# Attention phase: reordered per-head schedule on the tensor, vector, scalar and GPSIMD queues

A Trainium2 kernel in raw Bass, reviewed for correctness before it was run.

## The reference

~~~python
import numpy as np
import jax
import jax.numpy as jnp
def _softmax(x, axis=-1):
    return jax.nn.softmax(x, axis=axis)
def _gelu(x):
    return jax.nn.gelu(x, approximate=True)
def _silu(x):
    return jax.nn.silu(x)
def _sigmoid(x):
    return jax.nn.sigmoid(x)
def _layernorm(x, axis=-1, eps=1e-05):
    m = jnp.mean(x, axis=axis, keepdims=True)
    v = jnp.var(x, axis=axis, keepdims=True)
    return (x - m) / jnp.sqrt(v + eps)
def _scatter_add(tgt, idx, src, axis=0):
    return tgt.at[idx].add(src)
def _segment_sum(src, seg, n):
    return jax.ops.segment_sum(src, seg, n)
kernel_name = 'mk_adaln_d1_jaxref_r4_e1bc7a'
def setup_inputs(seed: int=0):
    np.random.seed(seed)
    _w = jnp.asarray
    def _L0_attn_setup():
        import jax, jax.numpy as jnp
        import numpy as np
        B, S, HID = (4, 256, 256)
        H, D = (16, 64)
        NEG_INF = -10000000000.0
        def rope_alternate(inputs, position, min_timescale=1.0, max_timescale=10000.0):
            d = inputs.shape[-1]
            half = d // 2
            fraction = 2.0 * jnp.arange(half, dtype=jnp.float32) / d
            timescale = min_timescale * (max_timescale / min_timescale) ** fraction
            sinusoid = position[:, :, None, None] / timescale
            sin, cos = (jnp.sin(sinusoid), jnp.cos(sinusoid))
            first, second = jnp.split(inputs, 2, axis=-1)
            return jnp.concatenate([(first * cos - second * sin).astype(inputs.dtype), (second * cos + first * sin).astype(inputs.dtype)], axis=-1)
        key = jax.random.key(seed)
        k1, k2, k3 = jax.random.split(key, 3)
        x = jax.random.normal(k1, (B, S, HID), dtype=jnp.float32)
        wqkv = jax.random.normal(k2, (HID, 3 * H * D), dtype=jnp.float32) * (1.0 / np.sqrt(HID))
        wo = jax.random.normal(k3, (H * D, HID), dtype=jnp.float32) * (1.0 / np.sqrt(H * D))
        return {'x': x, 'wqkv': wqkv, 'wo': wo}
    _L0_attn_in = _L0_attn_setup()
    def _L0_ffn_setup():
        import jax, jax.numpy as jnp
        import numpy as np
        NUM_EXPERTS = 8
        HIDDEN = 256
        FFN = 1024
        BATCH = 2
        SEQ = 512
        key = jax.random.key(seed)
        k_x, k_g, k_u, k_d = jax.random.split(key, 4)
        scale_in = 1.0 / np.sqrt(HIDDEN)
        scale_mid = 1.0 / np.sqrt(FFN)
        return {'hidden_states': jax.random.normal(k_x, (BATCH, SEQ, HIDDEN), dtype=jnp.float32), 'Wg': jax.random.normal(k_g, (NUM_EXPERTS, HIDDEN, FFN), dtype=jnp.float32) * scale_in, 'Wu': jax.random.normal(k_u, (NUM_EXPERTS, HIDDEN, FFN), dtype=jnp.float32) * scale_in, 'Wd': jax.random.normal(k_d, (NUM_EXPERTS, FFN, HIDDEN), dtype=jnp.float32) * scale_mid}
    _L0_ffn_in = _L0_ffn_setup()
    _L0_c = _w((lambda *s: np.random.randn(*s).astype(np.float32) * 0.05)(8, 256))
    _L0_wmod = _w((lambda *s: np.random.randn(*s).astype(np.float32) * 0.05)(256, 6 * 256) * 256 ** (-0.5))
    _d = {'L0_attn_x': _L0_attn_in['x'], 'L0_attn_wqkv': _L0_attn_in['wqkv'], 'L0_attn_wo': _L0_attn_in['wo'], 'L0_ffn_Wg': _L0_ffn_in['Wg'], 'L0_ffn_Wu': _L0_ffn_in['Wu'], 'L0_ffn_Wd': _L0_ffn_in['Wd'], 'L0_c': _L0_c, 'L0_wmod': _L0_wmod}
    _x0 = _d['L0_attn_x']
    _d['L0_attn_x'] = jax.random.normal(jax.random.fold_in(jax.random.key(seed), 1), (8, 512, 256), dtype=_x0.dtype)
    del _x0
    return _d
def reference(L0_attn_x, L0_attn_wqkv, L0_attn_wo, L0_ffn_Wg, L0_ffn_Wu, L0_ffn_Wd, L0_c, L0_wmod):
    def _L0_attn_ref(x, wqkv, wo):
        import jax, jax.numpy as jnp
        import numpy as np
        B, S, HID = (4, 256, 256)
        H, D = (16, 64)
        NEG_INF = -10000000000.0
        def rope_alternate(inputs, position, min_timescale=1.0, max_timescale=10000.0):
            d = inputs.shape[-1]
            half = d // 2
            fraction = 2.0 * jnp.arange(half, dtype=jnp.float32) / d
            timescale = min_timescale * (max_timescale / min_timescale) ** fraction
            sinusoid = position[:, :, None, None] / timescale
            sin, cos = (jnp.sin(sinusoid), jnp.cos(sinusoid))
            first, second = jnp.split(inputs, 2, axis=-1)
            return jnp.concatenate([(first * cos - second * sin).astype(inputs.dtype), (second * cos + first * sin).astype(inputs.dtype)], axis=-1)
        b, s, _ = x.shape
        qkv = jnp.einsum('bsh,hf->bsf', x, wqkv).reshape(b, s, 3, H, D)
        q, k, v = (qkv[:, :, 0], qkv[:, :, 1], qkv[:, :, 2])
        pos = jnp.broadcast_to(jnp.arange(s, dtype=jnp.float32)[None, :], (b, s))
        q = rope_alternate(q, pos)
        k = rope_alternate(k, pos)
        q = q / jnp.sqrt(jnp.float32(D)).astype(q.dtype)
        logits = jnp.einsum('bqhd,bkhd->bhqk', q, k)
        causal = jnp.where(jnp.tril(jnp.ones((s, s), dtype=bool))[None, None], 0.0, NEG_INF).astype(logits.dtype)
        probs = jax.nn.softmax(logits + causal, axis=-1)
        ctx = jnp.einsum('bhqk,bkhd->bqhd', probs, v).reshape(b, s, H * D)
        return jnp.einsum('bsf,fh->bsh', ctx, wo)
    def _L0_ffn_ref(hidden_states, Wg, Wu, Wd):
        import jax, jax.numpy as jnp
        import numpy as np
        NUM_EXPERTS = 8
        HIDDEN = 256
        FFN = 1024
        BATCH = 2
        SEQ = 512
        B, S, H = hidden_states.shape
        x = hidden_states.reshape(-1, H)
        def expert_step(acc, w):
            wg, wu, wd = w
            h = jax.nn.silu(x @ wg) * (x @ wu)
            return (acc + h @ wd, None)
        acc, _ = jax.lax.scan(expert_step, jnp.zeros_like(x), (Wg, Wu, Wd))
        return acc.reshape(B, S, H)
    x = L0_attn_x
    mod = (_silu(L0_c) @ L0_wmod).reshape(L0_c.shape[0], 6, 1, -1)
    sa, ca, ga, sb, cb, gb = (mod[:, 0], mod[:, 1], mod[:, 2], mod[:, 3], mod[:, 4], mod[:, 5])
    ga = (2 * (ga >= 0) - 1) * jnp.maximum(jnp.abs(ga), 0.25)
    gb = (2 * (gb >= 0) - 1) * jnp.maximum(jnp.abs(gb), 0.25)
    h = _layernorm(x, axis=-1) * (1 + ca) + sa
    x = x + ga * _L0_attn_ref(h, L0_attn_wqkv, L0_attn_wo)
    h = _layernorm(x, axis=-1) * (1 + cb) + sb
    x = x + gb * _L0_ffn_ref(h, L0_ffn_Wg, L0_ffn_Wu, L0_ffn_Wd)
    return x
_drawn_inputs = setup_inputs
def setup_inputs(seed=0):
    import zlib
    import numpy as np
    out = dict(_drawn_inputs(seed))
    spreads = {}
    factors = {}
    for name, (base, spread) in spreads.items():
        noise = np.random.default_rng([zlib.crc32(name.encode()), seed]).standard_normal(out[name].shape)
        drawn = base * np.exp(spread * noise) if base else spread * noise
        out[name] = jnp.asarray(drawn.astype(out[name].dtype))
    for name, factor in factors.items():
        out[name] = (out[name] * factor).astype(out[name].dtype)
    return out
~~~

## The kernel before

This version passed the check below.

Parts that the change does not touch are left out, as marked.

~~~python
import concourse.bass as bass
from concourse import mybir
from contextlib import ExitStack
F32 = mybir.dt.float32
F16 = mybir.dt.float16
I32 = mybir.dt.int32
ACT = mybir.ActivationFunctionType
ALU = mybir.AluOpType
AX = mybir.AxisListType
P = 128
B = 8
S = 512
C = 256
H = 16
D = 64
E = 8
F = 1024
KC = C // P
TT = S // P
G = 4
HG = H // G
CC = H * D // P
FC = F // P
EPS = 1e-5
TINY = 1e-30
EXPONENT = 0x7F800000
H_SCALE = 2.0 ** 13
W_SCALE = 2.0 ** 9
O_SCALE = 2.0 ** 14
QK_SHIFT = 2.0 ** -17
V_SHIFT = 2.0 ** -13
MAX_UNIT = 2.0 ** 15
LOGIT_SCALE = (1.0 / 8.0) / (H_SCALE * W_SCALE * QK_SHIFT) ** 2
ATTN_UNSCALE = 1.0 / (H_SCALE * W_SCALE * V_SHIFT * O_SCALE)
SILU_UNSCALE = 1.0 / (H_SCALE * W_SCALE)
MID_SHIFT = 2.0 ** -19
DOWN_UNSCALE = 1.0 / (H_SCALE * W_SCALE * MID_SHIFT * O_SCALE)
LOG_EXP_SET = 6
WOFF = [0, 512, 896, 1152]
PW = 1280
MASKED = -2.0 ** 15
def flat(ap):
    return ap.rearrange("p a n -> p (a n)")
def three_passes(nc, out, stationary, moving, first, last):
    s, m = stationary, moving
    nc.tensor.matmul(out, s[0], m[0], start=first, stop=False)
    nc.tensor.matmul(out, s[0], m[1], start=False, stop=False)
    return nc.tensor.matmul(out, s[1], m[0], start=False, stop=last)
# ... lines 49 to 58 left out
def adaln_block_kernel(nc, x, wqkv, wo, wg, wu, wd, cT, wmod, cosT, sinT, out, x1_dram, rows_dram):
    ctx = ExitStack()
    with ctx:
        def sb(stack, name, shape, dt=F32):
            return stack.enter_context(nc.sbuf_tensor(name, shape, dt))
        def sem(stack, name):
            return stack.enter_context(nc.semaphore(name))
        bank = [ctx.enter_context(nc.psum_tensor(f"bank{i}", [P, 512], F32)) for i in range(8)]
# ... lines 67 to 272 left out
        with ExitStack() as st:
# ... lines 274 to 302 left out
            Q, K, V = 0, 1, 2
            AHEAD = 5
            STACK = 4 * 16
            pair = (bank[6], bank[7])
            def ready(eng, s, n):
                if not isinstance(n, int) or n > 0:
                    eng.wait_ge(s, n)
            def turn(b, h):
                if isinstance(b, int) and b == 0:
                    return AHEAD + h - h // HG
                return AHEAD + 12 + 15 * (b - 1) + h
# ... lines 314 to 320 left out
            with nc.Block() as block:
                @block.sync
                def _(sp):
                    x_v = x.rearrange("(n p) c -> p n c", p=P)
                    x1_v = x1_dram.rearrange("(n p) c -> p n c", p=P)
                    def stack(b, n, what):
# ... lines 327 to 331 left out
                        for quad in range(4):
# ... lines 333 to 336 left out
                            else:
                                sp.dma_start(k_stack[to, n % 2], half[:, :, quad // 2]).then_inc(k_stacked, 16)
                    def batch(b, first):
                        stack(b, 1, K)
                        stack(b, 2, Q)
                        stack(b, 2, K)
                        stack(b, 3, Q)
                        stack(b, 3, K)
                        if not first:
                            sp.wait_ge(x1_done, 2 * b)
                            sp.dma_start(x1_v[:, bass.ds((b - 1) * TT, TT), :], x1_t[:]).then_inc(x1_stored, 16)
                        stack(b, 4, Q)
                        if not first:
                            sp.wait_ge(x1_stored, 16 * b)
                            sp.wait_ge(xhat_done, b)
# ... lines 352 to 361 left out
                    sp.dma_start(x1_v[:, (B - 1) * TT:B * TT, :], x1_t[:]).then_inc(x1_stored, 16)
                    sp.wait_ge(x1_stored, 16 * B)
                    sp.wait_ge(q_stacked, STACK * (G * B + 2))
                @block.tensor
                def _(pe):
                    def proj(b, n, what, t):
                        ready(pe, pair_free, t)
                        b, g = ((b + 1) % B, n - G) if n >= G else (b, n)
                        if what in (Q, K):
                            for half in range(2):
                                for k in range(KC):
                                    h = (flat(hT_hi[:, bass.ds(b, 1), k, :]), flat(hT_lo[:, bass.ds(b, 1), k, :]))
                                    cols = slice((2 * what + half) * P, (2 * what + half + 1) * P)
                                    w = (wqkv_hi[:, k, g, cols], wqkv_lo[:, k, g, cols])
                                    last = three_passes(nc, pair[half][:], w, h, k == 0, k == KC - 1)
                        else:
                            for tt in range(TT):
                                for k in range(KC):
                                    rows = slice(tt * P, (tt + 1) * P)
                                    h = (flat(hT_hi[:, bass.ds(b, 1), k, rows]), flat(hT_lo[:, bass.ds(b, 1), k, rows]))
                                    w = (wqkv_hi[:, k, g, 4 * P:], wqkv_lo[:, k, g, 4 * P:])
                                    last = three_passes(nc, pair[tt // 2][:, (tt % 2) * C:(tt % 2 + 1) * C], h, w,
                                                        k == 0, k == KC - 1)
                        last.then_inc(pair_full, 1)
                    def scores_qk(b, h, qt):
                        par, i = (h // HG) % 2, h % HG
                        if i == 0 and qt == 0:
                            pe.wait_ge(q_stacked, STACK * (G * b + h // HG + 1))
                            pe.wait_ge(k_stacked, STACK * (G * b + h // HG + 1))
                        ready(pe, max_done, TT * (H * b + h) + qt - 1)
                        nc.tensor.matmul(bank[qt % 2][:, 0:(qt + 1) * P], q_stack[:, par, i, 0, qt * P:(qt + 1) * P],
                                         k_stack[:, par, i, 0:(qt + 1) * P], start=True, stop=False)
                        nc.tensor.matmul(bank[qt % 2][:, qt * P:(qt + 1) * P], ident_unit[:], max_mask[:],
                                         start=False, stop=True).then_inc(s_full, 1)
                    def scores_kq(b, h, kt):
                        par, i = (h // HG) % 2, h % HG
                        hh = H * b + h
                        at = 2 * P if kt == 3 else 0
                        to = bank[2 + min(kt, 2)][:, at:at + S - kt * P]
                        rows = slice(kt * P, (kt + 1) * P)
                        if kt < 3:
                            ready(pe, exp_done, 3 * (hh - 1) + kt + 1)
                        if kt == 0:
                            pe.wait_ge(diag_done, hh + 1)
                        nc.tensor.matmul(to, k_stack[:, par, i, rows], q_stack[:, par, i, 0, kt * P:], start=True, stop=False)
                        nc.tensor.matmul(to, k_stack[:, par, i, rows], q_stack[:, par, i, 1, kt * P:], start=False, stop=False)
                        last = nc.tensor.matmul(to, ones15[:], neg_max[:, h % 2, kt * P:], start=False, stop=True)
                        if kt != 2:
                            last.then_inc(st_full, 1)
                    def context(b, h):
                        par, i = (h // HG) % 2, h % HG
                        hh = H * b + h
                        pe.wait_ge(plo_done, hh + 1)
                        if i == 0:
                            pe.wait_ge(v_lo_done, G * b + h // HG + 1)
                        ready(pe, ctx_done, hh)
                        for kt in range(TT):
                            cols = slice(WOFF[kt], WOFF[kt] + S - kt * P)
                            v = (v_hi[:, par, kt * HG + i, :], v_lo[:, par, kt * HG + i, :])
                            last = three_passes(nc, bank[5][:, kt * P:], v, (p_hi[:, h % 2, cols], p_lo[:, h % 2, cols]),
                                                kt == 0, kt == TT - 1)
                        last.then_inc(pv_full, 1)
                    def output(b, half, t):
                        pe.wait_ge(pair_free, t)
                        if half == 0:
                            pe.wait_ge(ctx_split, CC * b + CC)
                        for tt in (2 * half, 2 * half + 1):
                            for c in range(CC):
                                rows = slice(tt * P, (tt + 1) * P)
                                c_part = (flat(ctx_hi[:, bass.ds(b % 2, 1), c, rows]), flat(ctx_lo[:, bass.ds(b % 2, 1), c, rows]))
                                last = three_passes(nc, pair[half][:, (tt % 2) * C:(tt % 2 + 1) * C], c_part,
                                                    (wo_hi[:, c, :], wo_lo[:, c, :]), c == 0, c == CC - 1)
                        last.then_inc(pair_full, 1)
                    def transposes(b, t):
                        pe.wait_ge(xhat_done, b + 1)
                        pe.wait_ge(pair_free, t)
                        for k in range(KC):
                            for tt in range(TT):
                                last = nc.tensor.transpose(pair[k][:, tt * P:(tt + 1) * P], xhat[:, tt, k * P:(k + 1) * P], ident32[:])
                        last.then_inc(pair_full, 1)
                    def batch(b, first):
                        for h in range(H):
                            g = h // HG
                            if not first or h >= 2:
                                context(b, h - 2)
                            scores_qk(b, h + 1, 0)
                            scores_qk(b, h + 1, 1)
                            scores_kq(b, h, 0)
                            scores_qk(b, h + 1, 2)
                            scores_kq(b, h, 1)
                            scores_qk(b, h + 1, 3)
                            scores_kq(b, h, 2)
                            scores_kq(b, h, 3)
                            if h % HG < 3:
                                n, what = ((g + 1, V), (g + 2, Q), (g + 2, K))[h % HG]
                                proj(b, n, what, turn(b, h))
                            elif not first and g < 2:
                                output(b - 1, g, turn(b, h))
                            elif not first and g == 2:
                                transposes(b - 1, turn(b, h))
                    for t, (n, what) in enumerate(((0, Q), (0, K), (1, Q), (1, K), (0, V))):
                        proj(0, n, what, t)
                    for qt in range(TT):
                        scores_qk(0, 0, qt)
                    batch(0, True)
                    with pe.Fori(1, B) as b:
                        batch(b, False)
                    context(B, -2)
                    context(B, -1)
                    for half in range(2):
                        output(B - 1, half, turn(B, half))
                    transposes(B - 1, turn(B, 2))
                @block.vector
                def _(dve):
                    def maxima(b, h):
                        hh = H * b + h
                        for qt in range(TT):
                            dve.wait_ge(s_full, TT * hh + qt + 1)
                            nc.vector.tensor_reduce(row_max[:, h % 2, qt:qt + 1], bank[qt % 2][:, 0:(qt + 1) * P], AX.X,
                                                    ALU.max).then_inc(max_done, 1)
                        dve.wait_ge(max_done, TT * hh + TT)
                        for qt in range(TT):
                            last = nc.vector.tensor_scalar(neg_max[:, h % 2, qt * P:(qt + 1) * P], ident16[:],
                                                           row_max[:, h % 2, qt:qt + 1], -1.0 / MAX_UNIT, ALU.mult, ALU.mult)
                        last.then_inc(diag_done, 1)
                    def release_pair():
                        nc.vector.tensor_copy(spare[:, 0:2], ident16[:, 0:2]).then_inc(pair_free, 1)
                    def rotate(b, n, what, t):
                        r = rope_no(b, n, what)
                        dve.wait_ge(pair_full, t + 1)
                        ready(dve, rope_sum, r)
                        nc.vector.tensor_tensor(rot_part[:, 0, :], pair[0][:], cos_t[:], ALU.mult)
                        nc.vector.tensor_tensor(rot_part[:, 3, :], pair[0][:], sin_t[:], ALU.mult)
                        nc.vector.tensor_tensor(rot_part[:, 1, :], pair[1][:], sin_t[:], ALU.mult)
                        nc.vector.tensor_tensor(rot_part[:, 2, :], pair[1][:], cos_t[:], ALU.mult).then_inc(rope_mul, 1)
                        dve.wait_ge(rope_mul, r + 1)
                        release_pair()
                    def rotated_lo(b, n, what):
                        dve.wait_ge(rope_hi, rope_no(b, n, what) + 1)
                        nc.vector.tensor_tensor(qk_split[:, what, :, 1, :], rot[:], qk_split[:, what, :, 0, :],
                                                ALU.subtract).then_inc(rope_lo, 1)
                    def values_lo(b, n):
                        dve.wait_ge(v_hi_done, G * b + n + 1)
                        for half in range(2):
                            for eo in range(2):
                                to, of = (value_part(v, n % 2, half, eo) for v in (v_lo, v_hi))
                                last = nc.vector.scalar_tensor_tensor(to, value_source(half, eo), V_SHIFT, of, ALU.mult, ALU.subtract)
                        last.then_inc(v_lo_done, 1)
                        dve.wait_ge(v_lo_done, G * b + n + 1)
                        release_pair()
                    def finish_context(b, h):
                        hh = H * b + h
                        mine = slice(0, D) if h % 2 == 0 else slice(D, P)
                        dve.wait_ge(recip_done, hh + 1)
                        nc.vector.tensor_tensor(ctx32[mine, :], bank[5][mine, :], recip[mine, :], ALU.mult).then_inc(ctx_done, 1)
                        if h % 2 == 1:
                            of, c = (b, h // 2) if h >= 0 else (b - 1, h // 2 + CC)
                            hi, lo = (flat(z[:, bass.ds(of % 2, 1), c, :]) for z in (ctx_hi, ctx_lo))
                            n = CC * b + h // 2 + 1
                            dve.wait_ge(ctx_done, hh + 1)
                            nc.vector.tensor_copy(hi, ctx32[:]).then_inc(ctx_part, 1)
                            dve.wait_ge(ctx_part, n)
                            nc.vector.tensor_tensor(lo, ctx32[:], hi, ALU.subtract).then_inc(ctx_split, 1)
                    def residual(b, half, t):
                        tiles = slice(2 * half, 2 * half + 2)
                        scaled = flat(xhat[:, tiles, :])
                        dve.wait_ge(pair_full, t + 1)
                        if half == 0:
                            dve.wait_ge(x_loaded, 16 * b + 16)
                        for j in range(2):
                            last = nc.vector.tensor_tensor(xhat[:, 2 * half + j, :], pair[half][:, j * C:(j + 1) * C],
                                                           flat(gate_rows[:, bass.ds(b, 1), :]), ALU.mult)
                        last.then_inc(gated, 1)
                        dve.wait_ge(gated, 2 * b + half + 1)
                        nc.vector.tensor_tensor(flat(x1_t[:, tiles, :]), scaled, flat(x1_t[:, tiles, :]), ALU.add).then_inc(x1_done, 1)
                        release_pair()
                        dve.wait_ge(x1_done, 2 * b + half + 1)
                        for tt in (2 * half, 2 * half + 1):
                            last = nc.vector.bn_stats(stats[:, tt, :], x1_t[:, tt, :])
                        last.then_inc(bn_done, 1)
                    def statistics(b):
                        dve.wait_ge(v_ready, 2)
                        dve.wait_ge(bn_done, 2 * b + 2)
                        for tt in range(TT):
                            last = nc.vector.bn_aggr(mean_var[:, tt, :], stats[:, tt, :])
                        last.then_inc(agg_done, 1)
                        dve.wait_ge(agg_done, b + 1)
                        nc.vector.tensor_scalar(var_eps[:, 0:TT], mean_var[:, 0:TT, 1], EPS, None, ALU.add).then_inc(var_done, 1)
                    def normalise(b):
                        dve.wait_ge(rstd_done, b + 1)
                        for tt in range(TT):
                            last = nc.vector.tensor_scalar(xhat[:, tt, :], x1_t[:, tt, :], mean_var[:, tt, 0:1], rstd[:, tt:tt + 1],
                                                           ALU.subtract, ALU.mult)
                        last.then_inc(xhat_done, 1)
                    def modulate(b, t, rotations):
                        dve.wait_ge(pair_full, t + 1)
                        dve.wait_ge(rope_sum, rotations)
                        for k in range(KC):
                            normalise_chunk(nc, dve, norm_tiles, pair[k][:], 1, b, k, b * KC + k, h32_done, hhi_done, hlo_done)
                        release_pair()
                    def batch(b, first):
                        for h in range(H):
                            g = h // HG
                            maxima(b, h + 1)
                            if not first or h >= 2:
                                finish_context(b, h - 2)
                            if h % HG == 0:
                                rotated_lo(b, g + 1, K)
                                if not first and g in (1, 2):
                                    residual(b - 1, g - 1, turn(b, h - 1))
                                if not first and g == 3:
                                    modulate(b - 1, turn(b, h - 1), rope_no(b, g + 1, K) + 1)
                            elif h % HG == 1:
                                values_lo(b, g + 1)
                                if not first and g == 2:
                                    statistics(b - 1)
                            elif h % HG == 2:
                                rotate(b, g + 2, Q, turn(b, h - 1))
                                if not first and g == 2:
                                    normalise(b - 1)
                            else:
                                rotated_lo(b, g + 2, Q)
                                rotate(b, g + 2, K, turn(b, h - 1))
                    for t, (n, what) in enumerate(((0, Q), (0, K), (1, Q))):
                        rotate(0, n, what, t)
                        rotated_lo(0, n, what)
                    rotate(0, 1, K, 3)
                    dve.wait_ge(v_ready, 2)
                    values_lo(0, 0)
                    maxima(0, 0)
                    batch(0, True)
                    with dve.Fori(1, B) as b:
                        batch(b, False)
                    finish_context(B, -2)
                    finish_context(B, -1)
                    for half in range(2):
                        residual(B - 1, half, turn(B, half))
                    statistics(B - 1)
                    normalise(B - 1)
                    modulate(B - 1, turn(B, 2), rope_no(B, 1, K) + 1)
                @block.scalar
                def _(act):
                    def exponents(b, h):
                        hh = H * b + h
                        ready(act, plo_done, hh - 1)
                        for j, (bk, w, to) in enumerate(((2, 512, 0), (3, 384, 512), (4, 384, 896))):
                            act.wait_ge(st_full, 3 * hh + j + 1)
                            nc.scalar.activation(p32[:, h % 2, to:to + w], bank[bk][:, 0:w], ACT.Exp,
                                                 scale=logit_scale[:]).then_inc(exp_done, 1)
                    def probs_hi(b, h):
                        hh = H * b + h
                        act.wait_ge(mask_done, hh + 1)
                        ready(act, pv_full, hh - 1)
                        nc.scalar.activation(p_hi[:, h % 2, :], p32[:, h % 2, :], ACT.Copy).then_inc(phi_done, 1)
                    def reciprocals(b, h):
                        hh = H * b + h
                        mine, sums = (slice(0, D), slice(D, P)) if h % 2 == 0 else (slice(D, P), slice(0, D))
                        act.wait_ge(pv_full, hh + 1)
                        ready(act, ctx_done, hh - 1)
                        nc.scalar.activation(recip[mine, :], bank[5][sums, :], ACT.Ln).then_inc(log_done, 1)
                        act.wait_ge(log_done, hh + 1)
                        nc.scalar.activation(recip[mine, :], recip[mine, :], ACT.Exp, scale=-1.0).then_inc(recip_done, 1)
                    def rotated_hi(b, n, what):
                        act.wait_ge(rope_sum, rope_no(b, n, what) + 1)
                        ready(act, q_stacked if what == Q else k_stacked, STACK * (G * b + n))
                        nc.scalar.activation(qk_split[:, what, :, 0, :], rot[:], ACT.Copy).then_inc(rope_hi, 1)
                    def values_hi(b, n, t):
                        act.wait_ge(pair_full, t + 1)
                        ready(act, pv_full, H * b + HG * (n - 1))
                        for half in range(2):
                            for eo in range(2):
                                last = nc.scalar.activation(value_part(v_hi, n % 2, half, eo), value_source(half, eo), ACT.Copy,
                                                            scale=V_SHIFT)
                        last.then_inc(v_hi_done, 1)
                    def batch(b, first):
                        for h in range(H):
                            g = h // HG
                            if not first or h >= 1:
                                probs_hi(b, h - 1)
                            if h % HG == 1:
                                values_hi(b, g + 1, turn(b, h - 1))
                            elif h % HG == 3:
                                rotated_hi(b, g + 2, Q)
                            elif h % HG == 0:
                                rotated_hi(b, g + 1, K)
                            if not first or h >= 2:
                                reciprocals(b, h - 2)
                            exponents(b, h)
                    nc.scalar.add_instruction(mybir.InstLoadActFuncSet(name=nc.get_next_instruction_name(), act_func_set_id=LOG_EXP_SET,
                                                                       engine=mybir.EngineType.Activation))
                    for n, what in ((0, Q), (0, K), (1, Q)):
                        rotated_hi(0, n, what)
                    act.wait_ge(v_ready, 2)
                    values_hi(0, 0, 4)
                    batch(0, True)
                    with act.Fori(1, B) as b:
                        batch(b, False)
                    probs_hi(B, -1)
                    reciprocals(B, -2)
                    reciprocals(B, -1)
                @block.gpsimd
                def _(pool):
                    def mask(b, h):
                        hh = H * b + h
                        pool.wait_ge(exp_done, 3 * hh + 3)
                        nc.gpsimd.tensor_tensor(spare[:, 2:4], ident16[:, 0:2], ident16[:, 0:2], ALU.add)
                        for kt in range(TT):
                            part = p32[:, h % 2, WOFF[kt]:WOFF[kt] + P]
                            last = nc.gpsimd.affine_select(out=part, in_=part, pattern=[[1, P]], compare_op=ALU.is_ge, fill=0.0,
                                                           base=0, channel_multiplier=-1)
                        last.then_inc(mask_done, 1)
                    def probs_lo(b, h):
                        hh = H * b + h
                        pool.wait_ge(phi_done, hh + 1)
                        nc.gpsimd.tensor_tensor(p_lo[:, h % 2, :], p32[:, h % 2, :], p_hi[:, h % 2, :], ALU.subtract).then_inc(plo_done, 1)
                    def rotate_sum(b, n, what):
                        r = rope_no(b, n, what)
                        pool.wait_ge(rope_mul, r + 1)
                        ready(pool, rope_lo, r)
                        nc.gpsimd.tensor_tensor(rot[:, 0, :], rot_part[:, 0, :], rot_part[:, 1, :], ALU.subtract)
                        nc.gpsimd.tensor_tensor(rot[:, 1, :], rot_part[:, 2, :], rot_part[:, 3, :], ALU.add).then_inc(rope_sum, 1)
                    def batch(b, first):
                        for h in range(H):
                            g = h // HG
                            if not first or h >= 1:
                                probs_lo(b, h - 1)
                            mask(b, h)
                            if h % HG == 2:
                                rotate_sum(b, g + 2, Q)
                            elif h % HG == 3:
                                rotate_sum(b, g + 2, K)
                            if not first and h == 9:
                                pool.wait_ge(var_done, b)
                                nc.gpsimd.tensor_tensor(rstd[:, 0:TT], var_eps[:, 0:TT], neg_half[:, 0:TT], ALU.pow).then_inc(rstd_done, 1)
                    nc.gpsimd.memset(v_hi[:], 1.0).then_inc(v_ready, 1)
                    nc.gpsimd.memset(v_lo[:], 0.0).then_inc(v_ready, 1)
                    for n, what in ((0, Q), (0, K), (1, Q), (1, K)):
                        rotate_sum(0, n, what)
                    batch(0, True)
                    with pool.Fori(1, B) as b:
                        batch(b, False)
                    probs_lo(B, -1)
                    pool.wait_ge(var_done, B)
                    nc.gpsimd.tensor_tensor(rstd[:, 0:TT], var_eps[:, 0:TT], neg_half[:, 0:TT], ALU.pow).then_inc(rstd_done, 1)
        attn.close()
        with ExitStack() as st:
            MC = KC * F
            acc = sb(st, "acc", [P, KC, B, S])
            w_f = sb(st, "w_f", [P, 3, MC])
            w_hi = sb(st, "w_hi", [P, 2, 3, MC], F16)
            w_lo = sb(st, "w_lo", [P, 2, 3, MC], F16)
            silu_t = sb(st, "silu_t", [P, 2, S])
            mid32 = sb(st, "mid32", [P, 2, S])
            mid_hi = sb(st, "mid_hi", [P, 2, S], F16)
            mid_lo = sb(st, "mid_lo", [P, 2, S], F16)
            w_amax = sb(st, "w_amax", [P, 4])
            w_amax_all = sb(st, "w_amax_all", [P, 4])
            w_bound = sb(st, "w_bound", [P, 1])
            w_pow2 = sb(st, "w_pow2", [P, 2, 3])
            w_ipow2 = sb(st, "w_ipow2", [P, 2, 3])
            w_step = sb(st, "w_step", [P, 3])
            w_alpha = sb(st, "w_alpha", [P, 1])
            g_unscale = sb(st, "g_unscale", [P, 2])
            mid_scale = sb(st, "mid_scale", [P, 2])
            pgud = sb(st, "pgud", [P, 1])
            down_unscale = sb(st, "down_unscale", [P, 2])
            spare = sb(st, "spare_e", [P, 2])
            yT = sb(st, "yT", [P, 2, KC, S])
            x1_b = sb(st, "x1_b", [P, 2, TT, C])
            names = """w_in acc_zero const_done amax_done amax_reduced bound_done pow_done ipow_done alpha_done w_hi_done
                w_scaled w_split scal_a scal_b scal_done g_full u_full silu_done mid_done mhi_done mlo_done y_full y_free
                yT_done tr_full res_done x1_in0 x1_in1 stored0 stored1""".split()
            (w_in, acc_zero, const_done, amax_done, amax_reduced, bound_done, pow_done, ipow_done, alpha_done, w_hi_done,
             w_scaled, w_split, scal_a, scal_b, scal_done, g_full, u_full, silu_done, mid_done, mhi_done, mlo_done, y_full, y_free,
             yT_done, tr_full, res_done, x1_in0, x1_in1, stored0, stored1) = (sem(st, "e_" + n) for n in names)
            x1_in, stored = (x1_in0, x1_in1), (stored0, stored1)
            g_bank, u_bank, y_bank = bank[0:2], bank[2:4], (bank[4:6], bank[6:8])
            PIECE = MC // 4
            def chunk_no(e, t, j):
                return (e * B + t) * FC + j
            with nc.Block() as block:
                @block.sync
                def _(sp):
                    wg_v = wg.rearrange("e (k p) n -> e p k n", p=P)
                    wu_v = wu.rearrange("e (k p) n -> e p k n", p=P)
                    wd_v = wd.rearrange("e (k p) n -> e p k n", p=P)
                    x1_v = x1_dram.rearrange("(n p) c -> p n c", p=P)
                    out_v = out.rearrange("(n p) c -> p n c", p=P)
                    def load(e):
                        for i, w in enumerate((wg_v, wu_v, wd_v)):
                            src = w[bass.ds(e, 1)].rearrange("e p k n -> (e p) k n")
                            sp.dma_start(w_f[:, i, :].rearrange("p (k n) -> p k n", k=src.shape[1]), src).then_inc(w_in, 16)
                    def load_x1(t, a):
                        sp.dma_start(x1_b[:, a], x1_v[:, bass.ds(t * TT, TT), :]).then_inc(x1_in[a], 16)
                    load(0)
                    sp.wait_ge(w_split, 3)
                    load(1)
                    for a in range(2):
                        load_x1(a, a)
                    with sp.Fori(0, E // 2) as ep:
                        for p in range(2):
                            sp.wait_ge(w_split, (2 * ep + p) * 3 + 6)
                            load((2 * ep + p + 2) % E)
                    sp.wait_ge(w_in, 48 * (E + 2))
                    with sp.Fori(0, B // 2 - 1) as tp:
                        for a in range(2):
                            sp.wait_ge(res_done, 2 * tp + a + 1)
                            sp.dma_start(out_v[:, bass.ds((2 * tp + a) * TT, TT), :], x1_b[:, a]).then_inc(stored[a], 16)
                            sp.wait_ge(stored[a], 16 * tp + 16)
                            load_x1(2 * tp + a + 2, a)
                    for a in range(2):
                        sp.wait_ge(res_done, B - 1 + a)
                        sp.dma_start(out_v[:, (B - 2 + a) * TT:(B - 1 + a) * TT, :], x1_b[:, a]).then_inc(stored[a], 16)
                    for a in range(2):
                        sp.wait_ge(stored[a], 16 * (B // 2))
                @block.tensor
                def _(pe):
                    def tokens(t, k):
                        return flat(hT_hi[:, bass.ds(t, 1), k, :]), flat(hT_lo[:, bass.ds(t, 1), k, :])
# ... lines 781 to 986 left out
def rotary_tables():
# ... lines 988 to 992 left out
    return [np.ascontiguousarray(np.tile(f(angle).astype(np.float32) * np.float32(QK_SHIFT), (HG, 1))) for f in (np.cos, np.sin)]
def kernel(L0_attn_x, L0_attn_wqkv, L0_attn_wo, L0_ffn_Wg, L0_ffn_Wu, L0_ffn_Wd, L0_c, L0_wmod):
# ... lines 995 to 1014 left out
    args = [nc.dram_tensor(n, a.shape, mybir.dt.from_np(a.dtype), kind="ExternalInput").ap() for n, a in arrays.items()]
    args.append(nc.dram_tensor("out", (B * S, C), F32, kind="ExternalOutput").ap())
    args.append(nc.dram_tensor("x1", (B * S, C), F32, kind="Internal").ap())
    args.append(nc.dram_tensor("rows", (2, 2, P, 2, S), F16, kind="Internal").ap())
# ... lines 1019 to 1022 left out
~~~

## The change

The change re-times the software pipeline of the attention phase without altering its arithmetic. The tensor queue issues all four `scores_kq` blocks of head h together, so the exponents can start earlier. The vector queue serves the projection bank pair before the row maxima, so the pair returns to the tensor engine sooner. The rotary work (`rotate_sum`, `rotated_hi`, the K `rotate`) also moves earlier, so the low halves and the stacking DMAs find their inputs ready.

~~~diff
--- before.py
+++ after.py
@@ -445,14 +445,12 @@
                             if not first or h >= 2:
                                 context(b, h - 2)
                             scores_qk(b, h + 1, 0)
                             scores_qk(b, h + 1, 1)
-                            scores_kq(b, h, 0)
+                            for kt in range(TT):
+                                scores_kq(b, h, kt)
                             scores_qk(b, h + 1, 2)
-                            scores_kq(b, h, 1)
                             scores_qk(b, h + 1, 3)
-                            scores_kq(b, h, 2)
-                            scores_kq(b, h, 3)
                             if h % HG < 3:
                                 n, what = ((g + 1, V), (g + 2, Q), (g + 2, K))[h % HG]
                                 proj(b, n, what, turn(b, h))
                             elif not first and g < 2:
@@ -561,28 +559,29 @@
                         release_pair()
                     def batch(b, first):
                         for h in range(H):
                             g = h // HG
-                            maxima(b, h + 1)
-                            if not first or h >= 2:
-                                finish_context(b, h - 2)
                             if h % HG == 0:
-                                rotated_lo(b, g + 1, K)
                                 if not first and g in (1, 2):
                                     residual(b - 1, g - 1, turn(b, h - 1))
                                 if not first and g == 3:
                                     modulate(b - 1, turn(b, h - 1), rope_no(b, g + 1, K) + 1)
                             elif h % HG == 1:
                                 values_lo(b, g + 1)
-                                if not first and g == 2:
-                                    statistics(b - 1)
                             elif h % HG == 2:
                                 rotate(b, g + 2, Q, turn(b, h - 1))
-                                if not first and g == 2:
-                                    normalise(b - 1)
                             else:
+                                rotate(b, g + 2, K, turn(b, h - 1))
                                 rotated_lo(b, g + 2, Q)
-                                rotate(b, g + 2, K, turn(b, h - 1))
+                            maxima(b, h + 1)
+                            if not first or h >= 2:
+                                finish_context(b, h - 2)
+                            if h % HG == 0:
+                                rotated_lo(b, g + 1, K)
+                            if not first and h == 9:
+                                statistics(b - 1)
+                            if not first and h == 10:
+                                normalise(b - 1)
                     for t, (n, what) in enumerate(((0, Q), (0, K), (1, Q))):
                         rotate(0, n, what, t)
                         rotated_lo(0, n, what)
                     rotate(0, 1, K, 3)
@@ -635,22 +634,22 @@
                         last.then_inc(v_hi_done, 1)
                     def batch(b, first):
                         for h in range(H):
                             g = h // HG
+                            if h % HG == 1:
+                                values_hi(b, g + 1, turn(b, h - 1))
                             if not first or h >= 1:
                                 probs_hi(b, h - 1)
-                            if h % HG == 1:
-                                values_hi(b, g + 1, turn(b, h - 1))
-                            elif h % HG == 3:
-                                rotated_hi(b, g + 2, Q)
-                            elif h % HG == 0:
-                                rotated_hi(b, g + 1, K)
                             if not first or h >= 2:
                                 reciprocals(b, h - 2)
                             exponents(b, h)
+                            if h % HG == 2:
+                                rotated_hi(b, g + 2, Q)
+                            elif h % HG == 3:
+                                rotated_hi(b, g + 2, K)
                     nc.scalar.add_instruction(mybir.InstLoadActFuncSet(name=nc.get_next_instruction_name(), act_func_set_id=LOG_EXP_SET,
                                                                        engine=mybir.EngineType.Activation))
-                    for n, what in ((0, Q), (0, K), (1, Q)):
+                    for n, what in ((0, Q), (0, K), (1, Q), (1, K)):
                         rotated_hi(0, n, what)
                     act.wait_ge(v_ready, 2)
                     values_hi(0, 0, 4)
                     batch(0, True)
@@ -684,13 +683,13 @@
                         for h in range(H):
                             g = h // HG
                             if not first or h >= 1:
                                 probs_lo(b, h - 1)
-                            mask(b, h)
                             if h % HG == 2:
                                 rotate_sum(b, g + 2, Q)
                             elif h % HG == 3:
                                 rotate_sum(b, g + 2, K)
+                            mask(b, h)
                             if not first and h == 9:
                                 pool.wait_ge(var_done, b)
                                 nc.gpsimd.tensor_tensor(rstd[:, 0:TT], var_eps[:, 0:TT], neg_half[:, 0:TT], ALU.pow).then_inc(rstd_done, 1)
                     nc.gpsimd.memset(v_hi[:], 1.0).then_inc(v_ready, 1)
~~~

## The check

The check is the build for the chip, then a run in the instruction-level simulator with its race detector on. The run must end, and the outputs must be finite and agree with the reference within bounds. The ways it can end:

A. it passes
B. a data race: two accesses to the same memory (SBUF, PSUM or DRAM) that nothing orders, a PSUM bank conflict among them
C. a semaphore race: a wait that different increments can meet, or an increment or clear that is not ordered with a wait and can change what the wait sees
D. deadlock or hang: instructions wait on each other for ever, whether the build finds the cycle, the simulator stops, or the run times out
E. NaN or inf turns up in an output or on the way
F. wrong values: finite, but they differ from the reference by more than the check allows
G. a read of memory that was never written or still holds another tile's data, or an access out of bounds
H. the build refuses the kernel: no space, an operand or instruction that the hardware rules do not allow, or a check of the builder such as low-precision accumulation
I. the chip stops the program with an error

## The review, before the run

Notation: step h is one trip of `for h in range(H)` on each queue, and hh = 16b+h.

**Deadlock, the first risk of a reorder.**
- Tensor step h: `context(h-2)` needs `plo_done` and `ctx_done` from step h-1. `scores_qk(h+1,0..1)` needs maxima of head h, made in vector step h-1. `scores_kq(h,*)` needs `diag_done` hh+1 (vector step h-1) and `exp_done` up to 3(hh-1)+3 (scalar step h-1).
- `scores_qk(h+1,2..3)` now sits behind all four `scores_kq`. So `maxima(h+1)` waits for `exponents(h-1)`, which never needs vector step h.
- h%4==1: `values_lo` leads the vector step and waits for `values_hi`, which now leads the scalar step. That waits `pv_full` ≥ 16b+4g, which is `context(4g-1)`, the first item of tensor step 4g+1. Its inputs are `probs_lo(4g-1)` from pool step 4g and `finish_context(4g-2)` from vector step 4g. No cycle.
- h%4==2: `rotate_sum(Q)` precedes `mask`. It needs `rope_mul` from the head of vector step h and `rope_lo` from step 4g. `rotated_hi(Q)` follows `exponents(h)`.
- h%4==3: `rotate(K)` needs `rope_sum` from pool step h-1. `rotated_lo(Q)` needs `rope_hi` from scalar step h-1. `rotate_sum(K)` needs both vector items, which now precede `maxima`. `rotated_hi(K)` comes last on scalar. No cycle.
- h=9/10: pool finishes `mask(9)`, then waits `var_done`. `statistics` needs only tensor step 9 and scalar step 9. `normalise` closes step 10, and `transposes` is in step 11.

**Counts.**
- `rope_hi` increments keep the order 0Q, 0K, 1Q, 1K, then 2Q to 5K per batch. The prologue gains (1,K), and (b,5,K) is the next batch's (1,K).
- The last trip makes one unneeded `rotated_hi(B-1,5,K)`. Its `rope_sum` is produced, its `k_stacked` bound is 64·33, and stacks 0..32 exist. `diag_done` already ended with an unwaited increment, so that is not new.
- Bank pair: each step still releases one turn, 12 in batch 0 and 15 afterwards, matching `turn`.

**Buffers used again.**
- `qk_split` K high half is written one step earlier, still behind `STACK * (G * b + n)`, which means stack n-1 has fully landed. That stack itself follows `rope_lo`.
- `rot`: `ready(pool, rope_lo, r)` covers both readers, since `rotated_lo` follows `rope_hi`.
- `rot_part`: `ready(dve, rope_sum, r)` is unchanged.
- `neg_max` slot (h+1)%2 is written after `s_full` 4(hh+1)+4, behind `scores_kq(h-1)` in the tensor queue. The Trainium skill's "TensorE: Matmul & The Clock Gate" says matmuls complete in program order.
- `q_stack`/`k_stack`: all reads of head 4g+3 end with `scores_kq(4g+3,3)`. The two moved `scores_qk` read head h+1, whose own `scores_kq` come later still.
- `v_hi`/`v_lo`, `p32`, `p_hi`, `ctx32`, `recip`, `x1_t`, `xhat`: waits are unchanged and none relied on the old order.

**PSUM.**
- Banks 0/1 alternate behind `max_done`. Banks 2–4 stay behind `exp_done`.
- In bank 4, `kt=3` starts after the `kt=2` group has ended, so clearing the bank's written bits costs nothing (skill page "PSUM — Partial Sum Buffer").
- Bank 5 is untouched. On banks 6/7 the scalar read precedes the vector read through `v_hi_done`.

**Numerics and build.** No operand, shape or scale changes. The extra fp16 copy holds values of the same scale as the existing dummy K.

**Least trusted place.** At h=12 `modulate` now runs before `rotated_lo(b, 4, K)`; it used to run after. Its scratch inside `norm_tiles` is not shown. It waits `rope_sum` ≥ `rope_no(b,4,K)+1`, the same guard that `rotate` uses for `rot_part`, so a scratch in `rot_part` is safe. If the scratch shared bytes with `rot`, K of the next batch's first group would be overwritten while scalar reads it. The choice of semaphore speaks for `rot_part`. The hidden waits of `stack` are the other unseen part; `st_full` of group n-2 fits both orders.

Chances: A 80%, B 8%, C 2%, D 5%, E 1%, F 3%, G 0.5%, H 0.3%, I 0.2%.
Forecast: A.

## The result

The version failed with a data race.

~~~text
RaceCondition: Single-core race (core 0)
WRITE(ctx32) without proper synchronization with prior op READ(ctx32) which is DVE instruction #2232, but this WRITE is only synchronized with DVE instructions through #2231.
Prior Instruction I-4809 : DVE TensorTensor out=[dt.float16@ctx_lo_set:R[DVE_tmp_4810][[8192, 128], [1, 512]]] in=[dt.float32@ctx32_set:[[512, 128], [1, 512]], dt.float16@ctx_hi_set:R[DVE_tmp_4804][[8192, 128], [1, 512]]] op=AluOpType.subtract  update:S[ctx_split]++1
Current Instruction I-4815 : DVE TensorTensor wait:S[recip_done]>=127 out=[dt.float32@ctx32_set:[[512, 64], [1, 512]]] in=[dt.float32@bank5_set:[[512, 64], [1, 512]], dt.float32@recip_set:[[512, 64], [1, 512]]] op=AluOpType.mult  update:S[ctx_done]++1
~~~

## The repair

A later version passed the same check. Against the failing version:

~~~diff
--- before.py
+++ after.py
@@ -504,18 +504,20 @@
                             for eo in range(2):
                                 to, of = (value_part(v, n % 2, half, eo) for v in (v_lo, v_hi))
                                 last = nc.vector.scalar_tensor_tensor(to, value_source(half, eo), V_SHIFT, of, ALU.mult, ALU.subtract)
                         last.then_inc(v_lo_done, 1)
                         dve.wait_ge(v_lo_done, G * b + n + 1)
                         release_pair()
                     def finish_context(b, h):
                         hh = H * b + h
                         mine = slice(0, D) if h % 2 == 0 else slice(D, P)
+                        if h % 2 == 0:
+                            ready(dve, ctx_split, CC * b + h // 2)
                         dve.wait_ge(recip_done, hh + 1)
                         nc.vector.tensor_tensor(ctx32[mine, :], bank[5][mine, :], recip[mine, :], ALU.mult).then_inc(ctx_done, 1)
                         if h % 2 == 1:
                             of, c = (b, h // 2) if h >= 0 else (b - 1, h // 2 + CC)
                             hi, lo = (flat(z[:, bass.ds(of % 2, 1), c, :]) for z in (ctx_hi, ctx_lo))
                             n = CC * b + h // 2 + 1
                             dve.wait_ge(ctx_done, hh + 1)
                             nc.vector.tensor_copy(hi, ctx32[:]).then_inc(ctx_part, 1)
                             dve.wait_ge(ctx_part, n)
~~~

## Why

**The fault.** `finish_context` reuses one buffer, `ctx32`, without a wait for its last reader. An odd head ends with `nc.vector.tensor_tensor(lo, ctx32[:], hi, ALU.subtract).then_inc(ctx_split, 1)`, which reads all of `ctx32`. The next even head overwrites partitions 0 to 63 with `nc.vector.tensor_tensor(ctx32[mine, :], bank[5][mine, :], recip[mine, :], ALU.mult)`. The only wait that `finish_context` itself puts in front of that write is `dve.wait_ge(recip_done, hh + 1)`.

That wait does not reach the subtract. `reciprocals` runs behind `pv_full`, and the tensor engine's `context` waits `ready(pe, ctx_done, hh)`. `ctx_done` is incremented by the previous head's multiply, which comes before the copy and the subtract. The vector queue's own wait `dve.wait_ge(ctx_part, n)` reaches the copy. This fits the message: the write is covered through #2231, and the subtract is #2232.

**Which trip.** The message waits for `recip_done` ≥ 127, so hh = 126. Step h calls `finish_context(b, h - 2)`, so a batch covers offsets -2 to 13. Head 126 = 16·8 - 2 is therefore only reached by `finish_context(B, -2)` after the loop. The constant 127 agrees, because inside `Fori` the bound depends on `b`. The prior read belongs to head 125, which is `finish_context(b, 13)` in step 15 of the last trip, b = 7.

**Why the old order passed.** Between an odd head and the next even one, the queue happened to wait on a later instruction of its own.
- Inside the steps it still does. The next step runs `maxima(b, h + 1)` before `finish_context`, and `dve.wait_ge(max_done, TT * hh + TT)` waits on vector reductions issued after the subtract. This holds in both versions, also from step 15 to step 0 of the next trip.
- After the loop there is no `maxima`. In the old step 15, `finish_context` was followed by `rotate(b, g + 2, K, turn(b, h - 1))`. That call contains `dve.wait_ge(rope_mul, r + 1)` on multiplies issued after the subtract, which covered the epilogue.
- The change puts `rotate` and `rotated_lo` ahead of `maxima` and `finish_context`. In step 15 neither h == 9 nor h == 10 applies, so the subtract is now the last vector instruction of the loop. The epilogue's multiply follows it directly.

**The repair.** It consists of `if h % 2 == 0:` and `ready(dve, ctx_split, CC * b + h // 2)`. For (B, -2) with CC = 8 the bound is 64 - 1 = 63. Head 125 is the 63rd odd head, and its subtract makes that increment. For any even head the bound counts exactly the pairs finished before it, and zero is skipped by `ready`. Odd heads write the other half behind the same wait on the same queue.

The wait cannot deadlock, since the subtract stands earlier in the same queue. It names the true last reader, so it cures the missing order and does not merely hide it. It no longer depends on the neighbours in the schedule. The shown repair has no other line, and the reordering itself stays in the version that passed. The rest of the change was therefore sound under this check.

**Not settled.** No run isolates the `rope_mul` wait as the one that covered the old epilogue. That follows from the code and from the old version passing. The identification of #2231 with the copy is also read from code order.

## On a chip

Probably only the checker objects: by the hold model in the Trainium skill's "VectorE: DVE Perf Modes", the multiply reads PSUM from partition 0 after the last PSUM read started at partition 64, so it would start only once every earlier Vector instruction had finished. The page calls this a model, and the stale data it measured between consecutive Vector instructions comes from reads after writes, not from this write after a read. No chip run of this kernel is shown.

## The review in hindsight

The review missed the fault and gave B 8%. The step that went wrong is "`v_hi`/`v_lo`, `p32`, `p_hi`, `ctx32`, `recip`, `x1_t`, `xhat`: waits are unchanged and none relied on the old order." The waits are indeed unchanged, but `ctx32` has no wait for its last reader, so it could only be safe through its neighbours. That is reliance on order, and it was assumed away for eight buffers in one line.

The printed code was enough to show it. `ctx_split` is incremented by the subtract, yet no vector-queue code shown waits on it. Asking what stands between one odd and one even `finish_context` gives `maxima` in every step, and nothing between step 15 and `finish_context(B, -2)`. The review walked the steps but not the seam between the loop and the epilogue on the vector queue.

Its least trusted place, the scratch of `modulate`, was not the fault; that order remains in the version that passed.

## What to carry to other kernels

When instructions on one queue are reordered, list each buffer that the queue both reads and later overwrites, and name the semaphore that orders the two. If it belongs to an unrelated step that merely stood in between, the reorder may remove it. Check the last loop trip against the epilogue separately, because the epilogue often lacks the steps that supplied the order. A wait on the last reader's own semaphore, at the count which that reader makes, does not depend on unrelated steps in between. Check this for each reader of the buffer, on every queue.
